# A change to a kernel

A Trainium2 kernel in raw Bass. Each change is traced through the code before it is run; then its result is given, and at the end why.

## The inputs

The reference program's inputs, by name, type and shape:

~~~text
x: float32 [3125, 128]
src: int32 [103125]
dst: int32 [103125]
edge_attr_64: float32 [103125, 64]
edge_type_64: int32 [103125]
edge_weight1: float32 [103125, 1]
node_vec1: float32 [3125, 1]
L0_gnn_query_embedding: float32 [1, 128]
L0_gnn_relation_embeddings: float32 [64, 128]
L0_gnn_Wq: float32 [256, 128]
L0_gnn_bq: float32 [128]
L0_gnn_Wk: float32 [256, 128]
L0_gnn_bk: float32 [128]
L0_gnn_Wv: float32 [128, 128]
L0_gnn_bv: float32 [128]
L0_gnn_Wo: float32 [128, 128]
L0_gnn_bo: float32 [128]
L1_gnn_W1: float32 [128, 128]
L1_gnn_a_src1: float32 [8, 16]
L1_gnn_a_dst1: float32 [8, 16]
L1_gnn_b1: float32 [128]
L1_gnn_W2: float32 [128, 128]
L1_gnn_a_src2: float32 [8, 16]
L1_gnn_a_dst2: float32 [8, 16]
L1_gnn_b2: float32 [128]
L2_gnn_Wq: float32 [128, 128]
L2_gnn_bq: float32 [128]
L2_gnn_Wk: float32 [128, 128]
L2_gnn_bk: float32 [128]
L2_gnn_Wv: float32 [128, 128]
L2_gnn_bv: float32 [128]
L2_gnn_We: float32 [64, 8]
L2_gnn_be: float32 [8]
L2_gnn_Wc1: float32 [1, 32]
L2_gnn_bc1: float32 [32]
L2_gnn_Wc2: float32 [32, 8]
L2_gnn_bc2: float32 [8]
L2_gnn_Wd1: float32 [1, 16]
L2_gnn_bd1: float32 [16]
L2_gnn_Wd2: float32 [16, 8]
L2_gnn_bd2: float32 [8]
L2_gnn_Wo: float32 [128, 128]
L2_gnn_bo: float32 [128]
L2_gnn_gamma: float32 [128]
L2_gnn_beta: float32 [128]
~~~

## The kernel

This version passes the check below. Parts that the changes do not touch are left out, as marked.

~~~python
from contextlib import ExitStack, contextmanager
import concourse.bass as bass
from concourse import mybir
ALU = mybir.AluOpType
ACT = mybir.ActivationFunctionType
AX = mybir.AxisListType
F32 = mybir.dt.float32
BF16 = mybir.dt.bfloat16
F16 = mybir.dt.float16
I32 = mybir.dt.int32
U32 = mybir.dt.uint32
P = 128
HEADS = 8
HALF = 4
SLOTS = 2 * HALF
RUN = 64
RC = RUN // SLOTS
EP = 125
BIG = 1e30
START = -1e29
EPS = 1e-5
RSQRT_SEED = 1597463007.0
KEYCAP = 4000
KEYSTEP = 4096
FEWEST = 3
# ... lines 26 to 31 stand in the diff
    def __init__(self, semaphore):
        self.semaphore, self.count = semaphore, 0
    def one(self):
        self.count += 1
        return 1
    def clear(self):
        count, self.count = self.count, 0
        return count
def heads(ap):
    return ap.rearrange("p (h d) -> p h d", h=HEADS)
def program(nc, a, out):
    N, D = a["x"].shape
    E = a["src"].shape[0]
    NB = -(-N // P)
    NPAD = NB * P
    TAIL = N - (NB - 1) * P
    EC = E // EP
    assert EP * EC == E and D == P
    HD = D // HEADS
    ED = a["edge_attr_64"].shape[1]
    CH, HB = 5, 3
    DVE_RANKS = 3 * NB // 5
    CB = 11
    FEARLY = EC // CB
    assert EC % (CH * HB) == 0 and EC % CB == 0 and FEARLY % 2 == 1
    CW = a["L2_gnn_Wc1"].shape[1]
    CG = P // CW
    NG = -(-NB // CG)
    RMAX = (E + E // P) // RUN + 2 * NB
    V = HD + 1
    HV = HEADS * V
    W0 = D + HV
    W1 = D + HEADS
    REC = 2 * HEADS
    TYPES = a["L0_gnn_relation_embeddings"].shape[0]
    SCALE = 1.0 / HD ** 0.5
    GN, PADS = N // NB, P - N // NB
    FIVE = 5
    assert N == NB * GN and PADS > 0 and NB == FIVE * FIVE
    NW = NB // WIDE
    assert NW * WIDE + 1 == NB
    PC = NB + 1 + NW
    MC = PC + FIRST
    OHC = PC + (WIDE - 1) * NW
    def pieces(c):
        if c <= NB:
            return [(c, min(c, NB - 1))]
        g = c - NB - 1
        return [(c if k == 0 else PC + (k - 1) * NW + g, g * WIDE + k) for k in range(WIDE)]
    LISTW = RUN + MORE
    KEYROW = RUN * TYPES
    assert TYPES & (TYPES - 1) == 0 and RUN & (RUN - 1) == 0 and NPAD * KEYROW < 1 << 24
    RCH = -(-RMAX // P)
    with ExitStack() as ctx:
        def sb(name, shape, dt=F32):
            return ctx.enter_context(nc.sbuf_tensor(name, shape, dt))
        made = {}
        scopes = [(ctx, made)]
        def s(name):
            for _, names in scopes:
                if name in names:
                    return names[name]
            owner, names = scopes[-1]
            names[name] = owner.enter_context(nc.semaphore(name))
            return names[name]
        @contextmanager
        def semaphores_of_a_stage():
            with ExitStack() as owner:
                scopes.append((owner, {}))
                yield
                scopes.pop()
        for name in ["weights_in", "info_stored", "cleared", "at_in", "placed_in", "run_in", "x_in", "table_stored",
                     "dve_chain", "act_chain", "pe_chain"]:
# ... lines 105 to 126 left out
        before = sb("before", [P, P])
# ... lines 128 to 204 left out
        with semaphores_of_a_stage(), ExitStack() as early:
# ... lines 206 to 245 left out
            with nc.Block() as block:
# ... lines 247 to 320 left out
                def _(pool):
# ... lines 322 to 356 left out
                    for b in range(NB):
                        pool.indirect_dma_start(info_d, bass.IndirectOffsetOnAxis(ap=rank_i[:, b:b + 1].bitcast(U32), axis=0),
# ... lines 359 to 642 left out
            with nc.Block() as block:
# ... lines 644 to 727 left out
                def _(pool):
                    pool.wait_ge(s("order_known_pool"), 1)
                    pool.sem_inc(s("order_known_pool"), -1)
                    with pool.If(is_unsorted(pool)):
                        pool.wait_ge(s("starts_stored"), 16)
                        pool.sem_inc(s("starts_stored"), -16)
                        with pool.Fori(0, EC) as c:
                            pool.wait_ge(s("column_ready"), 1)
                            pool.sem_inc(s("column_ready"), -1)
                            pool.indirect_dma_start(next_place[:], None, next_at,
                                                    bass.IndirectOffsetOnAxis(ap=here_i[:].bitcast(U32), axis=0)).then_inc(s("at_in"), 16)
                            pool.wait_ge(s("place_ready"), 1)
                            pool.sem_inc(s("place_ready"), -1)
                            pool.indirect_dma_start(rec_id, bass.IndirectOffsetOnAxis(ap=place_i[:].bitcast(U32), axis=0),
                                                    rec_c[:], None).then_inc(s("placed_in"), 16)
                            pool.indirect_dma_start(next_at, bass.IndirectOffsetOnAxis(ap=to_i[:].bitcast(U32), axis=0),
# ... lines 744 to 824 left out
        with semaphores_of_a_stage(), ExitStack() as mid:
# ... lines 826 to 880 left out
            with nc.Block() as block:
                @block.gpsimd
                def _(pool):
# ... lines 884 to 886 left out
                    def fetch(to, at, signal):
                        pool.indirect_dma_start(to[:].rearrange("p s w -> p (s w)"), None, rec_id,
                                                bass.IndirectOffsetOnAxis(ap=at[:].bitcast(U32), axis=0)).then_inc(s(signal), 16)
# ... lines 890 to 944 left out
                    for b in range(NB):
                        pool.indirect_dma_start(xs[:, b, :], None, a["x"],
                                                bass.IndirectOffsetOnAxis(ap=permx[:, b:b + 1].bitcast(U32), axis=0)).then_inc(s("x_in"), 16)
                    pool.wait_ge(s("x_in"), 16 * NB)
                @block.vector
                def _(dve):
# ... lines 951 to 981 left out
                    with dve.Fori(0, total) as r:
# ... lines 983 to 985 left out
                        for to, first, n, over_first in [(one_each, first_of, NB, over), (one_wide, first_of_w, 1 + NW, over_w)]:
# ... lines 987 to 989 left out
                            dve.tensor_reduce(best[:, 0:n], over_first[:].bitcast(U32), AX.X, ALU.min).then_inc(ch.semaphore, ch.one())
# ... lines 991 to 1056 left out
                    dve.tensor_scalar(most_i[:], most[:], float(FIRST + 1), float(MORE - FIRST - 1), ALU.max, ALU.add).then_inc(ch.semaphore, ch.one())
                    dve.wait_ge(ch.semaphore, ch.count)
                    dve.tensor_scalar(most_i[:], most_i[:], MORE.bit_length() - 1, None, ALU.logical_shift_right).then_inc(ch.semaphore, ch.one())
# ... lines 1060 to 1171 left out
        def edge_buffers(scope, n):
            def bb(name, shape, dt=F32):
                return scope.enter_context(nc.sbuf_tensor(f"{name}_{n}", shape, dt))
            lists = bb("run_idx", [P, RUNW], I32), bb("run_now", [P, RUNW], I32), {x: bb(f"idx_{x}", [P, SLOTS], I32) for x in BODIES}
# ... lines 1176 to 1185 left out
        def landed(x, h):
            return s(f"rows_in{this_pass[0]}_{x}{h}")
# ... lines 1188 to 1218 left out
        def dve_rsqrt(dve, ch, v, to, t, one_column=True):
# ... lines 1220 to 1261 left out
        def dve_project(dve, ch, meanwhile=None, normalise=False):
# ... lines 1263 to 1277 left out
        def dve_table(dve, ch, b, number):
            order = perm if number == 6 else permr
# ... lines 1280 to 1284 left out
        def dve_to_l0(dve, ch, b, wait, padding=False):
# ... lines 1286 to 1440 left out
        def chunk_l2(dve, ch, b, x, k):
# ... lines 1442 to 1444 left out
            for h in range(len(JOINED[x])):
                dve.wait_ge(s("copied"), 1)
                dve.sem_inc(s("copied"), -1)
# ... lines 1448 to 1480 left out
        def act_copy_l2(act, x, t):
            act.wait_ge(s("work_free"), 1)
            act.sem_inc(s("work_free"), -1)
            for n, (y, h) in enumerate(JOINED[x]):
# ... lines 1485 to 1489 left out
                act.sem_inc(s("copied"), 1)
# ... lines 1491 to 1515 left out
        def scatter(pool, stage, target, rows=P):
            pool.wait_ge(s("table_ready"), 1)
            pool.sem_inc(s("table_ready"), -1)
            pool.indirect_dma_start(target, bass.IndirectOffsetOnAxis(ap=stage_i[0:rows].bitcast(U32), axis=0),
# ... lines 1520 to 1612 left out
        def edge_pass(number, width, source, start, chunk, after, act_copy, act_after, pe_after, stage, target,
                      types=False, features=False, copies=False, frees=1, makes_features=None):
            before_this = NB * (number + 1)
            this_pass[0] = number
            with nc.Block() as block:
# ... lines 1618 to 1647 left out
                def _(pool):
                    ch = Chain(s("pool_chain"))
                    def run(r):
# ... lines 1651 to 1653 left out
                        pool.tensor_copy(run_now[:], run_idx[:]).then_inc(ch.semaphore, ch.one())
# ... lines 1655 to 1658 left out
                    def features_ahead():
# ... lines 1660 to 1663 left out
                        pool.indirect_dma_start(feat[:].rearrange("p s f -> p (s f)"), None, rec_ft,
                                                bass.IndirectOffsetOnAxis(ap=run_idx[:, RUN:RUN + 1].bitcast(U32), axis=0)).then_inc(s("feat_in"), 16)
# ... lines 1666 to 1669 left out
                    def gathers(x, k):
                        for h in BODIES[x]:
                            pool.wait_ge(s(f"rows_free_{x}{h}"), frees)
                            pool.sem_inc(s(f"rows_free_{x}{h}"), -frees)
                            if h == 0:
                                pool.wait_ge(s(f"rows_free_{x}1"), frees)
                                pool.tensor_copy(idx[x][:], run_now[:, bass.ds(k * SLOTS, SLOTS)]).then_inc(ch.semaphore, ch.one())
                                pool.wait_ge(ch.semaphore, ch.count)
                                pool.sem_inc(ch.semaphore, -ch.clear())
                            for n in range(HALF):
                                c = h * HALF + n
                                pool.indirect_dma_start(rows_of(x, h, width)[:, n, :], None, source,
                                                        bass.IndirectOffsetOnAxis(ap=idx[x][:, c:c + 1].bitcast(U32), axis=0)).then_inc(landed(x, h), 16)
# ... lines 1683 to 1815 left out
        def l0_pass(scope):
            before_this = NB
            source, target = table[0], table[1]
            LATE = 3
            WL = W0 + D
            def bb(name, shape, dt=F32):
                return scope.enter_context(nc.sbuf_tensor(f"{name}_l0", shape, dt))
            run_idx, run_now = bb("run_idx", [P, 2 * LISTW], I32), bb("run_now", [P, 2 * LISTW], I32)
            idx_a, idx_r = bb("idx_a", [P, FIRST], I32), bb("idx_r", [P, 2, MORE], I32)
# ... lines 1825 to 1829 left out
            land_a, va = bb("land_a", [P, FIRST, W0]), bb("va", [P, FIRST, HV])
            landings = bb("landings", [P, 2, MORE * WL])
            land_r, rows_r = [landings[:, k].rearrange("p (s w) -> p s w", w=WL) for k in range(2)]
# ... lines 1833 to 1844 left out
            landed_groups = [range(PC + c, PC + c + HALF) for c in range(0, FIRST, HALF)]
# ... lines 1846 to 1874 left out
            def turns_of_overflow(engine, r):
                return engine.value_load(rturn[0:1, bass.ds(r, 1)], min_val=1, max_val=-(-(RUN - FIRST) // MORE))
            def by_head(ap):
                return ap.rearrange("p s (h v) -> p s h v", h=HEADS)
            with nc.Block() as block:
                @block.sync
                def _(sp):
# ... lines 1882 to 1898 left out
                    def copy_overflow(r):
                        turns = turns_of_overflow(sp, r)
                        t0 = sp.value_load(rstart[0:1, bass.ds(r, 1)], min_val=0, max_val=RMAX * RUN // MORE)
                        with sp.Fori(0, turns) as i:
                            sp.wait_ge(s("got_r_l0"), (t0 + i) * (32 * MORE) + 32 * MORE)
                            sp.wait_ge(s("rows_r_free"), 1)
                            sp.sem_inc(s("rows_r_free"), -1)
                            sp.dma_start(rows_r, land_r).then_inc(s("moved"), 16)
                            sp.wait_ge(s("moved"), 16)
                            sp.sem_inc(s("moved"), -16)
                            sp.sem_inc(s("land_r_free"), 1)
# ... lines 1910 to 1912 left out
                    for g, m in enumerate(tiles):
                        sp.wait_ge(s(f"whole_free{g % 3}"), 1)
                        sp.sem_inc(s(f"whole_free{g % 3}"), -1)
                        sp.dma_start(whole[g % 3][:, 0:m], source[g * BANKC * P:(g * BANKC + m) * P].rearrange("(k p) w -> p k w", p=P)).then_inc(s(f"whole_in{g % 3}"), 16)
# ... lines 1917 to 1928 left out
                def _(pool):
                    ch = Chain(s("pool_chain"))
                    def copied():
                        pool.wait_ge(ch.semaphore, ch.count)
                        pool.sem_inc(ch.semaphore, -ch.clear())
                    def gather_first():
                        pool.wait_ge(s("list_in"), 16)
                        pool.sem_inc(s("list_in"), -16)
                        pool.wait_ge(s("land_a_free"), 2)
                        pool.sem_inc(s("land_a_free"), -2)
                        pool.tensor_copy(idx_a[:], run_idx[:, 0:FIRST]).then_inc(ch.semaphore, ch.one())
                        copied()
                        for c in range(FIRST):
                            pool.indirect_dma_start(land_a[:, c, :], None, source,
                                                    bass.IndirectOffsetOnAxis(ap=idx_a[:, c:c + 1].bitcast(U32), axis=0)).then_inc(s("got_a_l0"), 16)
                    def keep_list():
                        pool.tensor_copy(run_now[:], run_idx[:]).then_inc(ch.semaphore, ch.one())
                        copied()
                        pool.sem_inc(s("list_free"), 1)
                    def gathers(b):
                        r0, r1 = runs_of(pool, b)
                        with pool.Fori(r0, r1) as r:
                            turns = turns_of_overflow(pool, r)
                            gather_first()
                            with pool.Fori(0, turns) as i:
                                pool.wait_ge(s("land_r_free"), 1)
                                pool.sem_inc(s("land_r_free"), -1)
                                pool.tensor_copy(idx_r[:], run_now[:].rearrange("p (k s) -> p k s", k=2)[:, :, bass.ds(i * MORE + FIRST, MORE)]).then_inc(ch.semaphore, ch.one())
                                copied()
                                for c in range(MORE):
                                    pool.indirect_dma_start(land_r[:, c, 0:W0], None, source,
                                                            bass.IndirectOffsetOnAxis(ap=idx_r[:, 0, c:c + 1].bitcast(U32), axis=0)).then_inc(s("got_r_l0"), 16)
                                    pool.indirect_dma_start(land_r[:, c, W0:WL], None, rel_d,
                                                            bass.IndirectOffsetOnAxis(ap=idx_r[:, 1, c:c + 1].bitcast(U32), axis=0)).then_inc(s("got_r_l0"), 16)
                            keep_list()
                    def store_rows(b, stored):
                        pool.wait_ge(s("table_stored"), stored)
                        pool.tensor_copy(stage_i[:], permr[:, bass.ds(b, 1)]).then_inc(ch.semaphore, ch.one())
                        copied()
# ... lines 1968 to 1979 left out
                def _(dve):
# ... lines 1981 to 2054 left out
                    def main_chunk(b, r):
# ... lines 2056 to 2083 left out
                        dve.tensor_tensor(by_head(kp[:, PC:]), by_head(va[:]), wt[:, PC:MC].unsqueeze(3).broadcast_to([P, FIRST, HEADS, V]), ALU.mult).then_inc(ch.semaphore, ch.one())
# ... lines 2085 to 2089 left out
                    def turn(b):
                        first = MC - MORE
                        q = slots(blk(own0, b, 0, D), MORE)
                        k, v = rows_r[:, :, 0:D], rows_r[:, :, D:W0]
                        dve.tensor_tensor(k, k, rows_r[:, :, W0:WL], ALU.add).then_inc(ch.semaphore, ch.one())
# ... lines 2095 to 2102 left out
                        dve.tensor_tensor(by_head(v), by_head(v), wt[:, first:MC].unsqueeze(3).broadcast_to([P, MORE, HEADS, V]), ALU.mult).then_inc(ch.semaphore, ch.one())
                        scale_total()
                        dve.wait_ge(ch.semaphore, ch.count)
                        add_to_total(v, MORE)
                        dve.sem_inc(s("rows_r_free"), 1)
# ... lines 2108 to 2130 left out
                    dve.sem_inc(s("land_a_free"), 2)
# ... lines 2132 to 2137 left out
                    for name in ["land_r_free", "rows_r_free"]:
# ... lines 2139 to 2144 left out
                    for name, n in [("agg_free", 1), ("land_r_free", 1), ("rows_r_free", 1), ("land_a_free", 2)]:
# ... lines 2146 to 2151 left out
                def _(act):
# ... lines 2153 to 2157 left out
                    def take_landed(r):
                        act.wait_ge(s("got_a_l0"), r * (16 * FIRST) + 16 * FIRST)
# ... lines 2160 to 2163 left out
                        act.sem_inc(s("land_a_free"), 1)
# ... lines 2165 to 2214 left out
                    def runs_of_block(b):
                        r0, r1 = runs_of(act, b)
                        with act.Fori(r0, r1) as r:
# ... lines 2218 to 2220 left out
                            with act.Fori(0, turns):
                                exps(MC - MORE)
# ... lines 2223 to 2243 left out
                def _(pe):
# ... lines 2245 to 2259 left out
                    def keys(part, ready=None):
                        for n, of in part:
                            bank_for(n)
                            if of[0] >= PC:
# ... lines 2264 to 2270 left out
                                if n == 1:
# ... lines 2272 to 2274 left out
                                    pe.sem_inc(s("land_a_free"), 1)
# ... lines 2276 to 2325 left out
                    node_update()
                    with pe.Fori(2, NB) as b:
                        block_of(b)
                        to_conv()
                        node_update()
                    to_conv()
                    node_update()
                    to_conv()
                    pe.wait_ge(s("ps_free"), 1)
                    pe.sem_inc(s("ps_free"), -1)
        def conv_pass(number, after, act_after, pe_after, stage, target, scope, makes_features=None):
            before_this = NB * (number + 1)
            source = table[number]
            order = permr
            late = act_after is act_after_conv3
            state_free = "logit_free" if late else "hid_free"
            def bb(name, shape, dt=F32):
                return scope.enter_context(nc.sbuf_tensor(f"{name}_{number}", shape, dt))
            run_idx, run_now = bb("run_idx", [P, LISTW], I32), bb("run_now", [P, LISTW], I32)
            idx_a, idx_r = bb("idx_a", [P, FIRST], I32), bb("idx_r", [P, MORE], I32)
            loc = bb("loc", [P, PC * P], F16)
            oh = bb("oh", [P, OHC, P], BF16)
            tab = bb("tab", [P, NB, 3, W1], BF16)
            whole = [bb(f"whole{k}", [P, BANKC, W1]) for k in range(3)]
            land_a, land_r = bb("land_a", [P, FIRST, W1]), bb("land_r", [P, MORE, W1])
            rows, rows_r = bb("rows", [P, MC, W1]), bb("rows_r", [P, MORE, W1])
            prod = bb("prod", [P, MC, D])
            rest = [prod[:].rearrange("p c w -> p (c w)")[:, k * BANKC * W1:(k + 1) * BANKC * W1].rearrange("p (t w) -> p t w", w=W1) for k in range(2)]
            sc, sh = [bb(name, [P, MC + 1, HEADS]) for name in ("sc", "sh")]
            wt = ps_w[:, 0:(MC + 1) * HEADS].rearrange("p (s h) -> p s h", h=HEADS)
            sum_w = bb("sum_w", [P, HEADS])
            got = ps_got if makes_features else ps_got + bank[2:5]
            full = len(got)
            sizes = [min(BANKC, NB - g) for g in range(0, NB, BANKC)]
            columns = [range(g, min(g + BANKC, PC)) for g in range(0, PC, BANKC)]
            def tab_of(g):
                return tab[:, g * BANKC:g * BANKC + sizes[g]]
            def whole_of(g):
                return whole[g % 3][:, 0:sizes[g]]
            def rest_of(g):
                return rest[g % 2][:, 0:sizes[g]]
            def act_high(act, g):
                act.wait_ge(s(f"whole_in{g % 3}"), 16)
                act.sem_inc(s(f"whole_in{g % 3}"), -16)
                act.activation(tab_of(g)[:, :, 0], whole_of(g), ACT.Copy).then_inc(s("high_ready"), 1)
            def act_middle(act, g):
                act.wait_ge(s("rest_ready"), 1)
                act.sem_inc(s("rest_ready"), -1)
                act.activation(tab_of(g)[:, :, 1], rest_of(g), ACT.Copy).then_inc(s("middle_ready"), 1)
            def act_split(act, n):
                for g in range(n + 2 if n else 0, min(n + 3, len(sizes))):
                    act_high(act, g)
                for g in range(n + 1 if n else 0, min(n + 2, len(sizes))):
                    act_middle(act, g)
            def turns_of_overflow(engine, r):
                return engine.value_load(rturn[0:1, bass.ds(r, 1)], min_val=1, max_val=-(-(RUN - FIRST) // MORE))
            with nc.Block() as block:
                @block.sync
                def _(sp):
                    for k in range(3):
                        sp.sem_inc(s(f"whole_free{k}"), 1)
                    sp.sem_inc(s("list_free"), 1)
                    sp.sem_inc(s("loc_free"), 1)
                    def load_list(r):
                        sp.wait_ge(s("list_free"), 1)
                        sp.sem_inc(s("list_free"), -1)
                        sp.dma_start(run_idx[:], el_ovf[bass.ds(r, 1), :, 0:LISTW].rearrange("r p s -> p (r s)")).then_inc(s("list_in"), 16)
                    def load_loc(r):
                        sp.wait_ge(s("loc_free"), 1)
                        sp.sem_inc(s("loc_free"), -1)
                        sp.dma_start(loc[:], el_loc[bass.ds(r, 1), 0:PC].rearrange("r j p -> (r j p)").partition_broadcast(P)).then_inc(s("loc_in"), 16)
                    def copy_overflow(r):
# ... lines 2398 to 2410 stand in the diff
                    for g, m in enumerate(sizes):
                        sp.wait_ge(s(f"whole_free{g % 3}"), 1)
                        sp.sem_inc(s(f"whole_free{g % 3}"), -1)
                        sp.dma_start(whole[g % 3][:, 0:m], source[g * BANKC * P:(g * BANKC + m) * P].rearrange("(k p) w -> p k w", p=P)).then_inc(s(f"whole_in{g % 3}"), 16)
                        if number == 1 and g == 1:
                            sp.dma_start(own1[:], own1_d.rearrange("(b p) w -> p b w", p=P)).then_inc(s("own1_in"), 16)
                    load_list(1)
                    load_loc(1)
                    total = sp.value_load(rbounds[0:1, NB:NB + 1], min_val=2, max_val=RMAX)
                    with sp.Fori(2, (total + 1).with_bounds(min_val=3, max_val=RMAX + 1)) as r:
                        copy_overflow((r - 2).with_bounds(min_val=0, max_val=RMAX - 2))
                        load_list(r)
                        load_loc(r)
                    copy_overflow((total - 1).with_bounds(min_val=1, max_val=RMAX - 1))
                    sp.wait_ge(s("list_free"), 1)
                    sp.sem_inc(s("list_free"), -1)
                    sp.wait_ge(s("loc_free"), 1)
                    sp.sem_inc(s("loc_free"), -1)
                    for k in range(3):
                        sp.wait_ge(s(f"whole_free{k}"), 1)
                        sp.sem_inc(s(f"whole_free{k}"), -1)
                @block.gpsimd
                def _(pool):
                    ch = Chain(s("pool_chain"))
                    def copied():
                        pool.wait_ge(ch.semaphore, ch.count)
                        pool.sem_inc(ch.semaphore, -ch.clear())
                    def gather_first():
                        pool.wait_ge(s("list_in"), 16)
                        pool.sem_inc(s("list_in"), -16)
                        pool.wait_ge(s("land_a_free"), 1)
                        pool.sem_inc(s("land_a_free"), -1)
                        pool.tensor_copy(idx_a[:], run_idx[:, 0:FIRST]).then_inc(ch.semaphore, ch.one())
                        copied()
                        for c in range(FIRST):
                            pool.indirect_dma_start(land_a[:, c, :], None, source,
                                                    bass.IndirectOffsetOnAxis(ap=idx_a[:, c:c + 1].bitcast(U32), axis=0)).then_inc(s(f"got_a{number}"), 16)
                    def keep_list():
                        pool.tensor_copy(run_now[:], run_idx[:]).then_inc(ch.semaphore, ch.one())
                        copied()
                        pool.sem_inc(s("list_free"), 1)
                    def gathers(b):
                        r0, r1 = runs_of(pool, b)
                        with pool.Fori(r0, r1) as r:
# ... lines 2455 to 2467 stand in the diff
                        pool.tensor_copy(stage_i[:], order[:, bass.ds(b, 1)]).then_inc(ch.semaphore, ch.one())
                        pool.wait_ge(ch.semaphore, ch.count)
                        pool.sem_inc(ch.semaphore, -ch.clear())
                        scatter(pool, stage, target)
                    gather_first()
                    keep_list()
                    behind = 2 if late else 1
                    for b in range(behind):
                        gathers(b)
                    with pool.Fori(behind, NB) as b:
                        gathers(b)
                        store_rows(b - behind, 16 * (before_this - behind) + 16 * b)
                    for b in range(NB - behind, NB):
                        store_rows(b, 16 * (before_this + b))
                    pool.wait_ge(s("table_stored"), 16 * (before_this + NB))
                @block.vector
                def _(dve):
                    ch = Chain(s("dve_chain"))
                    def onehots():
                        dve.wait_ge(s("loc_in"), 16)
                        dve.sem_inc(s("loc_in"), -16)
                        dve.tensor_scalar(oh[:, 0:PC].rearrange("p c n -> p (c n)"), loc[:], iota_p[:], None, ALU.is_equal).then_inc(ch.semaphore, ch.one())
                        for k in range(1, WIDE):
                            dve.tensor_scalar(oh[:, PC + (k - 1) * NW:PC + k * NW].rearrange("p c n -> p (c n)"), loc[:, (NB + 1) * P:],
                                              iota_k[:, k:k + 1], None, ALU.is_equal).then_inc(ch.semaphore, ch.one())
                        dve.wait_ge(ch.semaphore, ch.count)
                        dve.sem_inc(s("oh_ready"), 1)
                        dve.sem_inc(s("loc_free"), 1)
                    def split_rest(g):
                        dve.wait_ge(s("high_ready"), 1)
                        dve.sem_inc(s("high_ready"), -1)
                        dve.tensor_tensor(rest_of(g), whole_of(g), tab_of(g)[:, :, 0], ALU.subtract).then_inc(ch.semaphore, ch.one())
                        dve.wait_ge(ch.semaphore, ch.count)
                        dve.sem_inc(s("rest_ready"), 1)
                        dve.sem_inc(s(f"whole_free{g % 3}"), 1)
                    def split_low(g):
                        dve.wait_ge(s("middle_ready"), 1)
                        dve.sem_inc(s("middle_ready"), -1)
                        dve.tensor_tensor(tab_of(g)[:, :, 2], rest_of(g), tab_of(g)[:, :, 1], ALU.subtract).then_inc(ch.semaphore, ch.one())
                        dve.wait_ge(ch.semaphore, ch.count)
                        dve.sem_inc(s("tab_ready"), 1)
                    def split_table():
                        split_rest(0)
                        for g in range(len(sizes)):
                            if g + 1 < len(sizes):
                                split_rest(g + 1)
                            split_low(g)
                        dve.sem_inc(ch.semaphore, -ch.clear())
                    def weigh(b, of, first, n, free, meanwhile=None, behind=None):
                        now = sc[:, first:first + n]
                        dve.tensor_tensor(now, of[:, :, D:W1], slots(blk(own1, b, W1, D + REC), n), ALU.add).then_inc(ch.semaphore, ch.one())
                        dve.wait_ge(ch.semaphore, ch.count)
                        dve.scalar_tensor_tensor(now, now, 0.2, now, ALU.mult, ALU.max).then_inc(ch.semaphore, ch.one())
                        dve.wait_ge(ch.semaphore, ch.count)
                        dve.tensor_reduce(top[:], sc[:, first:].rearrange("p s h -> p h s"), AX.X, ALU.max).then_inc(ch.semaphore, ch.one())
                        dve.wait_ge(ch.semaphore, ch.count)
                        dve.tensor_tensor(sh[:, first:], sc[:, first:], slots(top[:], MC + 1 - first), ALU.subtract).then_inc(ch.semaphore, ch.one())
                        dve.wait_ge(ch.semaphore, ch.count)
                        dve.sem_inc(s("shifted"), 1)
                        if meanwhile:
                            meanwhile()
                        dve.wait_ge(s("exped"), 1)
                        dve.sem_inc(s("exped"), -1)
                        dve.tensor_tensor(prod[:, 0:n].rearrange("p s (h d) -> p s h d", h=HEADS),
                                          of[:, :, 0:D].rearrange("p s (h d) -> p s h d", h=HEADS),
                                          wt[:, first:first + n].unsqueeze(3).broadcast_to([P, n, HEADS, HD]), ALU.mult).then_inc(s("rows_used"), 1)
                        dve.tensor_reduce(sum_w[:], wt[:, first:first + n].rearrange("p s h -> p h s"), AX.X, ALU.add).then_inc(ch.semaphore, ch.one())
                        dve.tensor_tensor(heads(sum_c[:]), heads(sum_c[:]), wt[:, MC].unsqueeze(2).broadcast_to([P, HEADS, HD]), ALU.mult).then_inc(ch.semaphore, ch.one())
                        dve.tensor_tensor(den[:], den[:], wt[:, MC], ALU.mult).then_inc(ch.semaphore, ch.one())
                        loaded = behind() if behind else None
                        dve.wait_ge(s("rows_used"), 1)
                        dve.sem_inc(s("rows_used"), -1)
                        dve.sem_inc(s(free), 1)
                        dve.wait_ge(ch.semaphore, ch.count)
                        dve.tensor_tensor(den[:], den[:], sum_w[:], ALU.add).then_inc(ch.semaphore, ch.one())
                        while n > 1:
                            half = n // 2
                            dve.tensor_tensor(prod[:, 0:half], prod[:, 0:half], prod[:, half:2 * half], ALU.add).then_inc(ch.semaphore, ch.one())
                            if n % 2:
                                dve.tensor_tensor(sum_c[:], sum_c[:], prod[:, n - 1], ALU.add).then_inc(ch.semaphore, ch.one())
                            dve.wait_ge(ch.semaphore, ch.count)
                            n = half
                        dve.tensor_tensor(sum_c[:], sum_c[:], prod[:, 0], ALU.add).then_inc(ch.semaphore, ch.one())
                        dve.wait_ge(ch.semaphore, ch.count)
                        dve.sem_inc(ch.semaphore, -ch.clear())
                        return loaded
                    def chunks(b):
                        m = sc[:, MC]
                        dve.tensor_copy(sum_c[:], blk(own1, b, 0, D)).then_inc(ch.semaphore, ch.one())
                        dve.memset(den[:], 1.0).then_inc(ch.semaphore, ch.one())
                        dve.tensor_tensor(m, blk(own1, b, D, W1), blk(own1, b, W1, D + REC), ALU.add).then_inc(ch.semaphore, ch.one())
                        dve.wait_ge(ch.semaphore, ch.count)
                        dve.scalar_tensor_tensor(m, m, 0.2, m, ALU.mult, ALU.max).then_inc(ch.semaphore, ch.one())
                        dve.wait_ge(ch.semaphore, ch.count)
                        dve.sem_inc(ch.semaphore, -ch.clear())
                        r0, r1 = runs_of(dve, b)
                        with dve.Fori(r0, r1) as r:
                            dve.wait_ge(s("rows_in"), 1)
                            dve.sem_inc(s("rows_in"), -1)
                            turns = weigh(b, rows[:], 0, MC, "rows_free", onehots, lambda: turns_of_overflow(dve, r))
                            with dve.Fori(0, turns):
# ... lines 2569 to 2575 stand in the diff
                    split_table()
                    if number == 1:
                        dve.wait_ge(s("own1_in"), 16)
                        dve.sem_inc(s("own1_in"), -16)
                    chunks(0)
                    def finish(b, stored):
                        after(dve, ch, b, lambda: dve.wait_ge(s("table_stored"), stored), None)
                        dve.wait_ge(ch.semaphore, ch.count)
                        dve.sem_inc(ch.semaphore, -ch.clear())
                    with dve.Fori(1, NB) as b:
                        finish(b - 1, 16 * (before_this - 1) + 16 * b)
                        chunks(b)
                    finish(NB - 1, 16 * (before_this + NB - 1))
                    dve.wait_ge(s(state_free), 1)
                    dve.sem_inc(s(state_free), -1)
                    if late:
                        dve.wait_ge(s("log_sums"), 1)
                        dve.sem_inc(s("log_sums"), -1)
# ... lines 2594 to 2600 stand in the diff
                def _(act):
                    act.preload_act_table(ACT.Exp)
                    def take_rows(of_pass=False):
                        act.wait_ge(s("rows_free"), 1)
                        act.sem_inc(s("rows_free"), -1)
                        for g, of in enumerate(columns):
                            if of_pass:
                                act_split(act, g)
                            m = len(of)
                            act.wait_ge(s(f"bank_full{g % full}"), 1)
                            act.sem_inc(s(f"bank_full{g % full}"), -1)
                            act.activation(rows[:, g * BANKC:g * BANKC + m].rearrange("p s w -> p (s w)"), got[g % full][:, 0:m * W1], ACT.Copy).then_inc(s(f"bank_free{g % full}"), 1)
                    def take_landed(r):
                        act.wait_ge(s(f"got_a{number}"), r * (16 * FIRST) + 16 * FIRST)
                        act.activation(rows[:, PC:], land_a[:], ACT.Copy).then_inc(s("act_chain"), 1)
                        act.wait_ge(s("act_chain"), 1)
                        act.sem_inc(s("act_chain"), -1)
                        act.sem_inc(s("land_a_free"), 1)
                        act.sem_inc(s("rows_in"), 1)
                    def exps(first):
                        act.wait_ge(s("shifted"), 1)
                        act.sem_inc(s("shifted"), -1)
                        act.activation(sc[:, MC], top[:], ACT.Copy)
                        act.activation(wt[:, first:], sh[:, first:], ACT.Exp).then_inc(s("exped"), 1)
                    def features_in(t, more):
                        act_copy_turned(act, 0)
                        if more:
                            act_attr_load(act, 0, t + 1)
                    def block_of(b, more, first=False):
                        r0, r1 = runs_of(act, b)
                        if not first and not late:
                            act_after(act, b - 1, before_this)
                        with act.Fori(r0, r1) as r:
                            exps(0)
                            turns = turns_of_overflow(act, r)
                            take_rows()
                            take_landed(r + 1)
                            with act.Fori(0, turns):
                                exps(MC - MORE)
                        if not first and late:
                            act_after(act, b - 1, before_this)
                        if makes_features:
                            act_store_features(act, 0, makes_features + b)
                            if more > 0:
                                features_in(makes_features + b + 1, more > 1)
                    if makes_features:
                        act.sem_inc(s("fts_free0"), 16)
                        act_attr_load(act, 0, makes_features)
                        features_in(makes_features, True)
                    take_rows(True)
                    take_landed(0)
                    block_of(0, 2, first=True)
                    with act.Fori(1, NB - 2) as b:
                        block_of(b, 2)
                    block_of(NB - 2, 1)
                    block_of(NB - 1, 0)
                    act_after(act, NB - 1, before_this)
                    if late:
                        act.activation(exp_sums[:], exp_sums[:], ACT.Ln).then_inc(s("log_sums"), 1)
                    if makes_features:
                        act.wait_ge(s("fts_free0"), 16)
                        act.sem_inc(s("fts_free0"), -16)
                @block.tensor
                def _(pe):
                    for k in range(full):
                        pe.sem_inc(s(f"bank_free{k}"), 1)
                    def get_rows(of_pass=False):
                        pe.wait_ge(s("oh_ready"), 1)
                        pe.sem_inc(s("oh_ready"), -1)
                        ready = 0
                        for g, of in enumerate(columns):
                            pe.wait_ge(s(f"bank_free{g % full}"), 1)
                            pe.sem_inc(s(f"bank_free{g % full}"), -1)
# ... lines 2674 to 2705 left out
        def sum_pass(number, stage, target):
            before_this = NB * (number + 1)
            source = table[number]
# ... lines 2709 to 2711 left out
            run_idx, run_now = sb("run_idx_l3", [P, LISTW], I32), sb("run_now_l3", [P, LISTW], I32)
            idx_r = sb("idx_r_l3", [P, MORE], I32)
# ... lines 2714 to 2718 left out
            land_a, land_r = sb("land_a_l3", [P, FIRST, D]), sb("land_r_l3", [P, MORE, D])
# ... lines 2720 to 2740 left out
            def turns_of_overflow(engine, r):
                return engine.value_load(rturn[0:1, bass.ds(r, 1)], min_val=1, max_val=-(-(RUN - FIRST) // MORE))
            with nc.Block() as block:
                @block.sync
                def _(sp):
# ... lines 2746 to 2759 left out
                    for g, m in enumerate(sizes):
                        sp.wait_ge(s(f"whole_free{g % 3}"), 1)
                        sp.sem_inc(s(f"whole_free{g % 3}"), -1)
                        sp.dma_start(whole[g % 3][:, 0:m], source[g * BANKC * P:(g * BANKC + m) * P].rearrange("(k p) w -> p k w", p=P)).then_inc(s(f"whole_in{g % 3}"), 16)
# ... lines 2764 to 2776 left out
                def _(pool):
                    ch = Chain(s("pool_chain"))
                    def gathers(b):
                        r0, r1 = runs_of(pool, b)
                        with pool.Fori(r0, r1) as r:
# ... lines 2782 to 2784 left out
                            pool.wait_ge(s("land_a_free"), 1)
                            pool.sem_inc(s("land_a_free"), -1)
                            pool.tensor_copy(run_now[:], run_idx[:]).then_inc(ch.semaphore, ch.one())
# ... lines 2788 to 2790 left out
                            for c in range(FIRST):
                                pool.indirect_dma_start(land_a[:, c, :], None, source,
                                                        bass.IndirectOffsetOnAxis(ap=run_now[:, c:c + 1].bitcast(U32), axis=0)).then_inc(s("got_a_l3"), 16)
                            with pool.Fori(0, turns) as i:
                                pool.wait_ge(s("land_r_free"), 1)
                                pool.sem_inc(s("land_r_free"), -1)
                                pool.tensor_copy(idx_r[:], run_now[:, bass.ds(i * MORE + FIRST, MORE)]).then_inc(ch.semaphore, ch.one())
                                pool.wait_ge(ch.semaphore, ch.count)
                                pool.sem_inc(ch.semaphore, -ch.clear())
                                for c in range(MORE):
                                    pool.indirect_dma_start(land_r[:, c, :], None, source,
                                                            bass.IndirectOffsetOnAxis(ap=idx_r[:, c:c + 1].bitcast(U32), axis=0)).then_inc(s("got_r_l3"), 16)
# ... lines 2803 to 2809 left out
                def _(dve):
# ... lines 2811 to 2847 left out
                    def chunks(b):
# ... lines 2849 to 2852 left out
                        with dve.Fori(r0, r1) as r:
                            turns = turns_of_overflow(dve, r)
                            t0 = dve.value_load(rstart[0:1, bass.ds(r, 1)], min_val=0, max_val=RMAX * RUN // MORE)
# ... lines 2856 to 2862 left out
                            dve.wait_ge(s("got_a_l3"), r * (16 * FIRST) + 16 * FIRST)
                            add_landed(land_a[:], "land_a_free")
                            onehots()
                            dve.sem_inc(ch.semaphore, -ch.clear())
                            with dve.Fori(0, turns) as i:
                                dve.wait_ge(s("got_r_l3"), (t0 + i) * (16 * MORE) + 16 * MORE)
                                add_landed(land_r[:], "land_r_free")
                                dve.sem_inc(ch.semaphore, -ch.clear())
                    for name in ["land_a_free", "land_r_free"]:
# ... lines 2872 to 2883 left out
                    for name in ["land_a_free", "land_r_free", "oh_ready"]:
# ... lines 2885 to 2930 left out
        with nc.Block() as block:
# ... lines 2932 to 2944 left out
            def _(pool):
                with pool.If(is_unsorted(pool)):
                    with pool.Fori(0, EC) as c:
                        pool.wait_ge(s("ft_c_in"), 32)
                        pool.sem_inc(s("ft_c_in"), -32)
                        pool.indirect_dma_start(ft_placed, bass.IndirectOffsetOnAxis(ap=place_c[:].bitcast(U32), axis=0),
# ... lines 2951 to 2954 left out
        with ExitStack() as scope:
            (run_idx, run_now, idx, msk, left2, typ, typ_d, onehot, feat, ft, sc, sh, wt, sw,
# ... lines 2957 to 2982 left out
~~~

## The check

Each version is built for the chip and then run in the instruction-level simulator with its race detector on. The run must end, and the outputs must be finite and agree with the reference within bounds. A version can fail by a data race, a semaphore race, a deadlock, NaN or inf, wrong values, a read of memory that it has not written, or a refusal by the build. The simulator fills memory that was never written with NaN and refuses most reads of bytes that still belong to an earlier tile.

## Change 1, to the kernel above

~~~diff
--- before.py
+++ after.py
@@ -26,6 +26,7 @@
 RUNW = RUN + 2
 FIRST = 8
 MORE = 4
+PAIR = 2
 WIDE = 3
 BANKC = 3
 class Chain:
@@ -2398,13 +2399,15 @@
                         turns = turns_of_overflow(sp, r)
                         t0 = sp.value_load(rstart[0:1, bass.ds(r, 1)], min_val=0, max_val=RMAX * RUN // MORE)
                         with sp.Fori(0, turns) as i:
-                            sp.wait_ge(s(f"got_r{number}"), (t0 + i) * (16 * MORE) + 16 * MORE)
-                            sp.wait_ge(s("rows_r_free"), 1)
-                            sp.sem_inc(s("rows_r_free"), -1)
-                            sp.dma_start(rows_r[:], land_r[:]).then_inc(s("moved"), 16)
-                            sp.wait_ge(s("moved"), 16)
-                            sp.sem_inc(s("moved"), -16)
-                            sp.sem_inc(s("land_r_free"), 1)
+                            for c in range(0, MORE, PAIR):
+                                sp.wait_ge(s(f"got_r{number}"), (t0 + i) * (16 * MORE) + 16 * (c + PAIR))
+                                if c == 0:
+                                    sp.wait_ge(s("rows_r_free"), 1)
+                                    sp.sem_inc(s("rows_r_free"), -1)
+                                sp.dma_start(rows_r[:, c:c + PAIR], land_r[:, c:c + PAIR]).then_inc(s("moved"), 16)
+                                sp.wait_ge(s("moved"), 16)
+                                sp.sem_inc(s("moved"), -16)
+                                sp.sem_inc(s(f"land_r_free{c}"), 1)
                             sp.sem_inc(s("rows_r_in"), 1)
                     load_list(0)
                     load_loc(0)
@@ -2455,13 +2458,14 @@
                             turns = turns_of_overflow(pool, r)
                             gather_first()
                             with pool.Fori(0, turns) as i:
-                                pool.wait_ge(s("land_r_free"), 1)
-                                pool.sem_inc(s("land_r_free"), -1)
-                                pool.tensor_copy(idx_r[:], run_now[:, bass.ds(i * MORE + FIRST, MORE)]).then_inc(ch.semaphore, ch.one())
-                                copied()
-                                for c in range(MORE):
-                                    pool.indirect_dma_start(land_r[:, c, :], None, source,
-                                                            bass.IndirectOffsetOnAxis(ap=idx_r[:, c:c + 1].bitcast(U32), axis=0)).then_inc(s(f"got_r{number}"), 16)
+                                for c in range(0, MORE, PAIR):
+                                    pool.wait_ge(s(f"land_r_free{c}"), 1)
+                                    pool.sem_inc(s(f"land_r_free{c}"), -1)
+                                    pool.tensor_copy(idx_r[:, c:c + PAIR], run_now[:, bass.ds(i * MORE + FIRST + c, PAIR)]).then_inc(ch.semaphore, ch.one())
+                                    copied()
+                                    for n in range(c, c + PAIR):
+                                        pool.indirect_dma_start(land_r[:, n, :], None, source,
+                                                                bass.IndirectOffsetOnAxis(ap=idx_r[:, n:n + 1].bitcast(U32), axis=0)).then_inc(s(f"got_r{number}"), 16)
                             keep_list()
                     def store_rows(b, stored):
                         pool.wait_ge(s("table_stored"), stored)
@@ -2569,7 +2573,7 @@
                                 dve.wait_ge(s("rows_r_in"), 1)
                                 dve.sem_inc(s("rows_r_in"), -1)
                                 weigh(b, rows_r[:], MC - MORE, MORE, "rows_r_free")
-                    for name in ["land_a_free", "land_r_free", "rows_free", "rows_r_free"]:
+                    for name in ["land_a_free", "land_r_free0", f"land_r_free{PAIR}", "rows_free", "rows_r_free"]:
                         dve.sem_inc(s(name), 1)
                     dve.sem_inc(s(state_free), 1)
                     onehots()
@@ -2594,7 +2598,7 @@
                         dve.tensor_tensor(xs[:], xs[:], exp_sums[:].unsqueeze(2).broadcast_to([P, NB, D]), ALU.subtract).then_inc(ch.semaphore, ch.one())
                         dve.wait_ge(ch.semaphore, ch.count)
                         dve.sem_inc(ch.semaphore, -ch.clear())
-                    for name in ["land_r_free", "rows_r_free", "land_a_free", "rows_in"]:
+                    for name in ["land_r_free0", f"land_r_free{PAIR}", "rows_r_free", "land_a_free", "rows_in"]:
                         dve.wait_ge(s(name), 1)
                         dve.sem_inc(s(name), -1)
                 @block.scalar
~~~

### Trace

1. Hunks in order.
 - New constant `PAIR = 2`.
 - SP `copy_overflow`: one wait on `got_r{number}` per turn becomes two. One copy `land_r` to `rows_r` becomes two half copies, and `land_r_free` becomes `land_r_free0` and `land_r_free2`.
 - Pool `gathers`: one index copy plus four gathers becomes two rounds of an index copy on `idx_r[:, c:c + PAIR]` plus two gathers. All gathers still increment `got_r{number}`.
 - DVE start: primes both new names with 1.
 - DVE end: drains both new names.

2. Shapes and indices. `range(0, MORE, PAIR)` gives c = 0, 2. Pool gathers columns 0, 1 and then 2, 3, and SP copies `[:, 0:2]` and then `[:, 2:4]`. The list slice starts at `i * MORE + FIRST + c`. With RUN = 64, `max_val` of turns is 56/4 = 14, so the last trip i = 13 reads 52+8+2 = 62 and 63. `LISTW` is 68, so this is within bounds. i = 0 reads 8, 9 and 10, 11, as before. Every column of `land_r` and `rows_r` is written once per turn, so coverage is complete.

3. Operand legality. The Pool copy is int32 SBUF to SBUF with 2 columns, and the offset operands are still `[P, 1]`. The SP copy is a plain fp32 SBUF to SBUF DMA with dim 0 the 128 partitions. The Trainium skill's rule that partitions come from dim 0 alone is kept. No buffer grows; there is one semaphore more in this pass. Nothing here points to a refusal.

4. Credits. Do the new names balance? DVE adds 1 to `land_r_free0` and, through `f"land_r_free{PAIR}"`, to `land_r_free2`. Each turn Pool takes 1 of each and SP gives 1 of each. The end takes 1 of each. `rows_r_free` is taken only at c = 0 and given once by `weigh`, and `rows_r_in` rises once per turn after both halves. These balance. No cycle appears either: Pool's pair 0 needs the earlier copy of half 0, and SP's c = 2 wait needs Pool's pair 1, whose credit came from the previous turn's c = 2 copy. No hang is seen on these lines.

5. `rows_r` hand-over. The half copy at c = 2 writes `rows_r[:, 2:4]` after the c = 0 wait on `rows_r_free`, in SP's own order. DVE reads after `rows_r_in`, which follows both waits on `moved`. Only one DMA at a time increments `moved`, since each is waited to 16 and cleared before the next. That semaphore is sound.

6. Now `got_r{number}`. In turn t0 + i = 0 the four gathers g0, g1, g2, g3 each add 16, so it ends at 64. Before the change SP waited for 0*64+64 = 64, with every issued gather included. Pool could issue no gather of the next turn until SP gave `land_r_free` after that wait and the copy. The count of 64 therefore meant exactly those four.

7. After the change, on the first turn both credits are 1. Pool takes `land_r_free0`, copies indices, issues g0 and g1, then takes `land_r_free2` at once, copies two more columns and issues g2 and g3. Nothing between them waits for g0 or g1: `copied()` waits only on the Pool chain. All four gathers can be in flight while SP sits at `wait_ge(got_r, 0 + 16 * 2)`, a wait for 32.

8. Can 32 be reached without g0 and g1 whole? The Trainium skill's DMA page says a gather from the Pool queue posts its +1 from each of 16 engines, which finish independently. It also says that two DMAs in flight sharing one semaphore can pass an intermediate wait early. For example g0 = 16, g1 = 10, g2 = 6 gives 32 with g1 still landing. Issue order on the one Pool queue does not close it, since completion across the engines is not ordered. The wait for 32 can thus be met by different increments.

9. The second wait too. In turn 0, SP copies half 0 and adds 1 to `land_r_free0`. Pool, after issuing g2 and g3, can go round to i = 1, take that credit, and issue g4 and g5 while g2 and g3 are unfinished. SP's wait for 64 then counts 32 from g0 and g1 plus any 32 of g2 to g5. A middle trip, t0 + i = 5, waits for 320+32 = 352 and then 384, with the same overlap. Only the very last c = 2 wait of the pass has no later gather behind it, because its total is every issued increment.

10. What follows from an early pass? SP's `dma_start(rows_r[:, 0:2], land_r[:, 0:2])` reads `land_r[:, 1]` while g1 may still write it, so a data race hangs on the same fault. `idx_r[:, 0:2]` is also rewritten in the next turn on the credit that this wait releases, while g1 may still read its indices. Both arise downstream of the ambiguous wait.

11. The neighbouring passing-code waits do not share this. `got_a{number}` is waited at r*128+128, all `FIRST` gathers of a run, and the next run's are gated by `land_a_free`, given after that wait. The list is safe: `keep_list` overwrites `run_now` only after all index copies have completed through `copied()`.

12. Weighing. Credits, indices, shapes and the `rows_r` hand-over hold. The fault is the shared counter: the threshold at 32 of each 64 is tested while gathers of the other pair may add to the same semaphore, already on the first overflow turn, and turns has `min_val=1`. The ambiguity is met at the wait, before the copy whose read would be a data race. A detector that follows semaphores should name the wait first, and one that only follows memory would name the `land_r` read. Wrong values would need unlucky timing. The expectation is a semaphore race, with a data race as the second possibility, and a pass only if gathers of one queue are taken to complete in order.

Verdict before the run: it fails with a semaphore race (chance of passing: 8 in 100).

### Result

The version failed with a semaphore race.

~~~text
SemaphoreRace: SP (I-5914) waits for semaphore $255 got_r1 >= 32, which can be met by Pool (I-6135) (incremented it to 16), Pool (I-6138) (incremented it to 32) and also by Pool (I-6152) (incremented it to 48), Pool (I-6155) (incremented it to 64): on hardware the wait may pass after either.
~~~

## Trying a fix

Step 8 found it: SP's I-5914 is the c = 0 wait for `got_r1` >= 32; Pool's I-6135 and I-6138 are g0 and g1, I-6152 and I-6155 are g2 and g3. Each half needs its own counter, consumed before its credit returns.

~~~diff
--- before.py
+++ after.py
@@ -2398,8 +2398,8 @@
                     def copy_overflow(r):
                         turns = turns_of_overflow(sp, r)
-                        t0 = sp.value_load(rstart[0:1, bass.ds(r, 1)], min_val=0, max_val=RMAX * RUN // MORE)
-                        with sp.Fori(0, turns) as i:
+                        with sp.Fori(0, turns):
                             for c in range(0, MORE, PAIR):
-                                sp.wait_ge(s(f"got_r{number}"), (t0 + i) * (16 * MORE) + 16 * (c + PAIR))
+                                sp.wait_ge(s(f"got_r_half{c}"), 16 * PAIR)
+                                sp.sem_inc(s(f"got_r_half{c}"), -16 * PAIR)
                                 if c == 0:
                                     sp.wait_ge(s("rows_r_free"), 1)
@@ -2466,5 +2466,5 @@
                                     for n in range(c, c + PAIR):
                                         pool.indirect_dma_start(land_r[:, n, :], None, source,
-                                                                bass.IndirectOffsetOnAxis(ap=idx_r[:, n:n + 1].bitcast(U32), axis=0)).then_inc(s(f"got_r{number}"), 16)
+                                                                bass.IndirectOffsetOnAxis(ap=idx_r[:, n:n + 1].bitcast(U32), axis=0)).then_inc(s(f"got_r_half{c}"), 16)
                             keep_list()
                     def store_rows(b, stored):
~~~

Each counter receives only its half's two gathers, 32 in all. The next two need `land_r_free0` or `land_r_free2`, given after the wait, the subtraction of 32 and the copy, so both waits are unambiguous. Both counters end at zero and serve every conv pass, which spares names among the semaphores. The risks are a left-out use of `got_r{number}` or a later fault that the first hid; both look small. Chance of passing: 88 in 100.

The patched version stopped with an error in the simulator.

~~~text
RuntimeError: Attempt to update semaphore #255 got_r_half0 but it's being used by a software dma
~~~

### A second try, on top of the first

The run shows that the first try's cause was right, since `SemaphoreRace` no longer appears, but its patch fell short. The message says that semaphore #255, `got_r_half0`, was updated while a software DMA uses it. The added line `sp.sem_inc(s(f"got_r_half{c}"), -16 * PAIR)` is that update: SP subtracts 32 from a count that Pool's gathers raise. The printed `got_a{number}` and `got_r_l0` avoid this by rising throughout a pass, with each wait's threshold computed from the run or turn. The halves need the same: one counter per half and pass, never lowered. Turn t0 + i then waits for (t0 + i) * 32 + 32 on either half, so `t0` and `i` must return. Because the counters keep their totals, `number` belongs in the name; a shared name would start the next pass above its thresholds.

~~~diff
--- before.py
+++ after.py
@@ -2398,8 +2398,8 @@
                     def copy_overflow(r):
                         turns = turns_of_overflow(sp, r)
-                        with sp.Fori(0, turns):
+                        t0 = sp.value_load(rstart[0:1, bass.ds(r, 1)], min_val=0, max_val=RMAX * RUN // MORE)
+                        with sp.Fori(0, turns) as i:
                             for c in range(0, MORE, PAIR):
-                                sp.wait_ge(s(f"got_r_half{c}"), 16 * PAIR)
-                                sp.sem_inc(s(f"got_r_half{c}"), -16 * PAIR)
+                                sp.wait_ge(s(f"got_r{number}_{c}"), (t0 + i) * (16 * PAIR) + 16 * PAIR)
                                 if c == 0:
                                     sp.wait_ge(s("rows_r_free"), 1)
@@ -2466,5 +2466,5 @@
                                     for n in range(c, c + PAIR):
                                         pool.indirect_dma_start(land_r[:, n, :], None, source,
-                                                                bass.IndirectOffsetOnAxis(ap=idx_r[:, n:n + 1].bitcast(U32), axis=0)).then_inc(s(f"got_r_half{c}"), 16)
+                                                                bass.IndirectOffsetOnAxis(ap=idx_r[:, n:n + 1].bitcast(U32), axis=0)).then_inc(s(f"got_r{number}_{c}"), 16)
                             keep_list()
                     def store_rows(b, stored):
~~~

No engine lowers a gather's counter any more. Each half gains 32 per turn, and its next gathers need `land_r_free0` or `land_r_free2`, given after the wait, so every threshold counts exactly the gathers issued so far on that half. The new cost is one semaphore more per conv pass than in the failing version, against the 256 on the core, of which some are reserved; left-out lines decide how many of the others are free. That and a fault still hidden remain the risks. Chance of passing: 88 in 100.

The patched version passed the check.

The last run confirms separate rising counters per half and pass; not run on a chip, it shows only that the check passes. This cures the fault and keeps both half copies. It costs one semaphore more per conv pass and gives up no overlap. In the first try "consumed before its credit returns" is false: the counter need not be lowered, and the simulator refused it. In the second try, "The run shows that the first try's cause was right" goes too far: that run stopped at the refused update, so the missing `SemaphoreRace` proved little; the last run bears the cause out. The other printed overflow passes still wait for whole turns.

## Why change 1 failed

DMAs in flight on one semaphore can fill each other's count, because their engines finish independently: the Trainium skill's DMA page gives this rule, and the first message shows the count of 32 open to g2 and g3. Before the change each threshold held every gather issued, and `land_r_free`, given after the wait and copy, held back the next turn.

The second rule comes from the simulator's refusal: SP may not subtract from a counter that a software DMA is using. Such a counter rises, and the threshold follows the turn.

By that page a chip could be harmed: SP could copy `land_r[:, 0:2]` before both rows landed (not run).

The trace in hindsight. The forecast before the change was right. Steps 7 and 8 decided it, and they hold. Step 3 holds in "there is one semaphore more in this pass": `land_r_free` becomes two names there; the patched version adds one more. The wait for 64 in step 9 and the early read of `land_r` and rewrite of `idx_r` in step 10 are not in a message (not run); the patched version has neither. Step 9 is false where it lets only the very last c = 2 wait of the pass have no later gather behind it. On the last turn of every run no later overflow gather can be in flight at that wait: the next run's come after `gather_first()`, whose `list_in` wait needs a list that SP loads only after `copy_overflow` of the run before. The doubt in step 12 about race or memory report is settled: the wait is named first.

To carry over. When one wait for a whole batch of DMAs is split into waits for parts, check whether the later parts' increments are ordered after the earlier wait or after the increments that it counts; if they are ordered after neither, add such an order or give each part its own semaphore.
